# A change to a kernel

A Trainium2 kernel in Tile for eight cores. Each change is traced through the code before it is run; then its result is given, and at the end why.

## The inputs

From the reference program:

~~~python
kernel_name = 'mk_seq_postln_d1_jaxref_r4_c9e7ab'
_drawn_inputs = setup_float32
def setup_float32(seed: int=0):
    np.random.seed(seed)
    _w = jnp.asarray
    def _L0_attn_setup():
        import jax, jax.numpy as jnp
        import numpy as np
        B, T, D_MODEL, D_STATE = (8, 512, 256, 64)
        key = jax.random.key(0)
        ks = jax.random.split(key, 11)
        def lecun(k, shape):
            fan_in = shape[0]
            return jax.random.normal(k, shape, jnp.float32) / jnp.sqrt(jnp.float32(fan_in))
        return {'x': jax.random.normal(ks[0], (B, T, D_MODEL), jnp.float32), 'W_in': lecun(ks[1], (D_MODEL, D_STATE)), 'b_in': jnp.zeros((D_STATE,), jnp.float32), 'W_gate': lecun(ks[2], (D_MODEL, D_MODEL)), 'b_gate': jnp.zeros((D_MODEL,), jnp.float32), 'A': lecun(ks[3], (D_STATE, D_STATE)), 'Bm': lecun(ks[4], (D_STATE, D_STATE)), 'C': lecun(ks[5], (D_MODEL, D_STATE)), 'D': lecun(ks[6], (D_MODEL, D_STATE)), 'W_out': lecun(ks[7], (D_MODEL, D_MODEL)), 'b_out': jnp.zeros((D_MODEL,), jnp.float32)}
    _L0_attn_in = _L0_attn_setup()
    def _L0_ffn_setup():
        import jax, jax.numpy as jnp
        import numpy as np
        def _binarize(w):
            alpha = jax.lax.stop_gradient(jnp.mean(jnp.abs(w), axis=1, keepdims=True))
            bw = alpha * jnp.sign(w)
            return w + jax.lax.stop_gradient(bw - w)
        key = jax.random.key(0)
        k1, k2, k3, k4, k5 = jax.random.split(key, 5)
        D, H = (256, 1024)
        x = jax.random.normal(k1, (64, 196, D), dtype=jnp.float32)
        w1 = jax.random.normal(k2, (H, D), dtype=jnp.float32) * 0.02
        b1 = jax.random.normal(k3, (H,), dtype=jnp.float32) * 0.02
        w2 = jax.random.normal(k4, (D, H), dtype=jnp.float32) * 0.02
        b2 = jax.random.normal(k5, (D,), dtype=jnp.float32) * 0.02
        return {'x': x, 'w1': w1, 'b1': b1, 'w2': w2, 'b2': b2}
    _L0_ffn_in = _L0_ffn_setup()
    _d = {'L0_attn_x': _L0_attn_in['x'], 'L0_attn_W_in': _L0_attn_in['W_in'], 'L0_attn_b_in': _L0_attn_in['b_in'], 'L0_attn_W_gate': _L0_attn_in['W_gate'], 'L0_attn_b_gate': _L0_attn_in['b_gate'], 'L0_attn_A': _L0_attn_in['A'], 'L0_attn_Bm': _L0_attn_in['Bm'], 'L0_attn_C': _L0_attn_in['C'], 'L0_attn_D': _L0_attn_in['D'], 'L0_attn_W_out': _L0_attn_in['W_out'], 'L0_attn_b_out': _L0_attn_in['b_out'], 'L0_ffn_w1': _L0_ffn_in['w1'], 'L0_ffn_b1': _L0_ffn_in['b1'], 'L0_ffn_w2': _L0_ffn_in['w2'], 'L0_ffn_b2': _L0_ffn_in['b2']}
    _x0 = _d['L0_attn_x']
    _d['L0_attn_x'] = jax.random.normal(jax.random.fold_in(jax.random.key(0), 1), (2, 4096, 256), dtype=_x0.dtype)
    del _x0
    return _d
def setup_float32(seed=0):
    import zlib
    import numpy as np
    out = dict(_drawn_inputs(seed))
    spreads = {'L0_attn_b_in': (0.0, 0.52), 'L0_attn_b_gate': (0.0, 0.727), 'L0_attn_b_out': (0.0, 0.1)}
    factors = {'L0_ffn_b1': 8.0, 'L0_ffn_b2': 2.923}
    for name, (base, spread) in spreads.items():
        noise = np.random.default_rng([zlib.crc32(name.encode()), seed]).standard_normal(out[name].shape)
        drawn = base * np.exp(spread * noise) if base else spread * noise
        out[name] = jnp.asarray(drawn.astype(out[name].dtype))
    for name, factor in factors.items():
        out[name] = (out[name] * factor).astype(out[name].dtype)
    return out
def setup_inputs():
    return {k: jnp.asarray(v).astype(jnp.bfloat16) for k, v in setup_float32(0).items()}
~~~

## The kernel

This version passes the check below.

~~~python
import ml_dtypes
import numpy as np
import concourse.bass as bass
import concourse.tile as tile
from concourse import mybir
from concourse.libnrt import PhysicalAddress, logical_to_physical_core_id
from concourse.masks import make_identity
from concourse.replica_groups import get_dma_mask_from_physical
BF = mybir.dt.bfloat16
F16 = mybir.dt.float16
F32 = mybir.dt.float32
AF = mybir.ActivationFunctionType
OP = mybir.AluOpType
AX = mybir.AxisListType
NT = 1024
L = 8
C = 128
HC = 3
WARM = 18
HALF = 64
UC = HALF + HC
EPS = 1e-5
PAY = 0
TOL = 2.0 ** -7
BIG = 3e38
TINY = 2.0 ** -126
NDUMMY = 4
PIECES = tuple((i, i + 1) for i in range(L))
PO = (0, 1, 2, 0, 1, 3, 2, 0)
def input_shard_spec():
    return {}
def kernel(tc, ins, outs):
    nc = tc.nc
    x = ins["L0_attn_x"]
    xf = x[:, :, :].rearrange("b t d -> (b t) d")
    of = outs[0][:, :, :].rearrange("b t d -> (b t) d")
    pid = nc.sync.partition_id()
    live = np.ones(8, np.float32)
    live[[0, 4]] = 0.0
    mtab = nc.inline_tensor(np.repeat(live[:, None], 64, 1))
    hal = HC * L
    ht = np.zeros((8, hal, hal + L * UC), np.float32)
    ht[:, :, 0:hal] = live[:, None, None] * np.eye(hal)
    mr = np.ones((8, 2, L, UC), np.float32)
    mr[:, 0, :, 0:HC] = live[:, None, None]
    ht[:, 0:2, hal:] = mr.reshape(8, 2, L * UC)
    htab = nc.inline_tensor(ht.astype(ml_dtypes.bfloat16))
    ftab = nc.inline_tensor(-np.eye(8, 1, dtype=np.float32))
    with tc.sbuf_pool(name="k", bufs=1) as kp, tc.psum_pool(name="ps", bufs=1) as pp, \
            tc.sbuf_pool(name="wk", bufs=4) as wk, tc.manual_schedule():
        body(tc, nc, ins, xf, of, pid, ftab, mtab, htab, kp, pp, wk)
def body(tc, nc, ins, xf, of, pid, ftab, mtab, htab, kp, pp, wk):
    def rows(nme):
        return ins[nme][:, :].rearrange("(k p) s -> p k s", p=128)
    def sb(shape, name, dt=BF):
        return kp.tile(shape, dt, name=name)
    win = sb([128, 2, 64], "win")
    w1 = sb([128, 8, 256], "w1")
    bm = sb([64, 64], "bm")
    am = sb([64, 64], "am")
    nc.scalar.dma_start(out=win[:], in_=rows("L0_attn_W_in"))
    nc.scalar.dma_start(out=bm[:], in_=ins["L0_attn_Bm"][:, :])
    nc.scalar.dma_start(out=am[:], in_=ins["L0_attn_A"][:, :])
    hm_t = sb([HC * L, HC * L + L * UC], "hm_t")
    pid_a = nc.scalar.partition_id()
    nc.scalar.dma_start(out=hm_t[:], in_=htab[bass.ds(pid_a, 1), :, :].rearrange("o p q -> (o p) q"))
    hd = hm_t[:, 0:HC * L]
    mrow = hm_t[0:2, HC * L:].rearrange("p (j c) -> p j c", j=L)
    ident = sb([128, 128], "ident")
    make_identity(nc, ident[:])
    bsel = sb([128, 2], "bsel")
    nc.gpsimd.memset(bsel[:], 0.0)
    for hf in range(2):
        nc.gpsimd.dma_start(out=bsel[hf * 64:hf * 64 + 64, hf:hf + 1], in_=ins["L0_attn_b_in"][:].unsqueeze(1))
    mask = sb([64, 1], "mask", F32)
    xs = sb([128, L, 256], "xs")
    xh = sb([HC * L, 256], "xh")
    xsrc = xf[bass.ds(pid * NT, NT), :].rearrange("(p j) d -> p j d", p=128)
    hbase = ((pid + 7) % 8) * NT + (NT - HC * L)
    nc.sync.dma_start(out=xs[:, 6:8, :], in_=xsrc[:, 6:8, :])
    nc.sync.dma_start(out=xh[:], in_=xf[bass.ds(hbase, HC * L), :])
    nc.sync.dma_start(out=xs[:, 0:3, :], in_=xsrc[:, 0:3, :])
    nc.sync.dma_start(out=xs[:, 3:6, :], in_=xsrc[:, 3:6, :])
    wg = sb([128, 2, 256], "wg")
    cdr = sb([128, 2, 2, 64], "cdr")
    wo = sb([128, 2, 256], "wo")
    w2 = sb([128, 2, 1024], "w2")
    nc.sync.dma_start(out=mask[:], in_=mtab[bass.ds(pid, 1), :].rearrange("o p -> p o"))
    nc.sync.dma_start(out=w1[:], in_=rows("L0_ffn_w1"))
    nc.sync.dma_start(out=w2[:], in_=rows("L0_ffn_w2"))
    nc.sync.dma_start(out=wo[:], in_=rows("L0_attn_W_out"))
    first = sb([1, 1], "first", F32)
    nc.sync.dma_start(out=first[:], in_=ftab[bass.ds(pid, 1), :])
    brow = sb([10, 128], "brow")
    bb = sb([128, 512], "bb")
    nc.gpsimd.dma_start(out=brow[0:2, :], in_=ins["L0_attn_b_gate"][:].rearrange("(k p) -> k p", p=128))
    nc.gpsimd.dma_start(out=brow[2:10, :], in_=ins["L0_ffn_b1"][:].rearrange("(k p) -> k p", p=128))
    nc.gpsimd.dma_start(out=bb[:, 0:256], in_=ins["L0_attn_b_out"][:].unsqueeze(0).broadcast_to([128, 256]))
    nc.gpsimd.dma_start(out=bb[:, 256:512], in_=ins["L0_ffn_b2"][:].unsqueeze(0).broadcast_to([128, 256]))
    scr = sb([128, 512], "scr")
    nc.vector.memset(scr[:], 0.0)
    tiny = sb([128, 8], "tiny", F32)
    nc.scalar.activation(tiny[:, 0:1], scr[:, 0:1], AF.Gelu)
    nc.scalar.dma_start(out=wg[:], in_=rows("L0_attn_W_gate"))
    nc.scalar.dma_start(out=cdr[:, 0, :, :], in_=rows("L0_attn_C"))
    nc.scalar.dma_start(out=cdr[:, 1, :, :], in_=rows("L0_attn_D"))
    bd = sb([128, 2, 128], "bd")
    nc.vector.memset(bd[:], 0.0)
    wbz = sb([128, 2, 2, 128], "wbz")
    nc.vector.memset(wbz[:], 0.0)
    cdz = sb([128, 2, 2, 256], "cdz")
    winz = sb([128, 2, 2, 128], "winz")
    nc.vector.memset(winz[:], 0.0)
    ident2 = sb([128, 128], "ident2")
    nc.gpsimd.tensor_scalar(ident2[:], ident[:], 2.0, None, OP.mult)
    dd = sb([128, 16], "dd", F32)
    nc.vector.memset(dd[:], 0.0)
    swp = sb([128, 128], "swp", F16)
    nc.gpsimd.tensor_copy(swp[:, 0:64], ident[:, 64:128])
    nc.gpsimd.tensor_copy(swp[:, 64:128], ident[:, 0:64])
    mhalf = sb([128, 2], "mhalf", F32)
    nc.vector.memset(mhalf[:], -0.5)
    nc.gpsimd.memset(cdz[:], 0.0)
    warm = pp.tile([128, 512], F32, name="warm", tag="P3")
    def dummy(n):
        for _ in range(n):
            nc.tensor.matmul(warm[:], scr[:, 0:128], scr[:], start=True, stop=True)
    dummy(NDUMMY)
    winT = sb([64, 2, 128], "winT")
    pw = pp.tile([64, 2, 128], BF, name="pwin", tag="a0")
    for k in range(2):
        nc.tensor.transpose(pw[:, k, :], win[:, k, :], ident[:])
    nc.vector.tensor_copy(winT[:], pw[:])
    dummy(1)
    pwb = pp.tile([128, 2, 64], F32, name="pwb", tag="a1")
    for k in range(2):
        nc.tensor.matmul(pwb[:, k, :], winT[:, k, :], bm[:], start=(k == 0), stop=(k == 1), skip_group_check=True)
    for hf in range(2):
        nc.vector.tensor_copy(bd[hf * 64:hf * 64 + 64, 0, hf * 64:hf * 64 + 64], bm[:])
    dummy(1)
    brb = sb([2, 128], "brb")
    pbb = pp.tile([2, 128], F32, name="pbb", tag="P0")
    nc.tensor.matmul(pbb[:], bsel[:], bd[:, 0, :], start=True, stop=True)
    for hf in range(2):
        nc.vector.tensor_copy(wbz[:, hf, :, hf * 64:hf * 64 + 64], pwb[:])
    nc.vector.tensor_copy(brb[:], pbb[:])
    dummy(1)
    bi32 = sb([128, 1], "bi32", F32)
    for hf in range(2):
        nc.gpsimd.tensor_copy(bd[hf * 64:hf * 64 + 64, 1, hf * 64:hf * 64 + 64], am[:])
    for hf in range(2):
        nc.gpsimd.tensor_copy(winz[:, hf, :, hf * 64:hf * 64 + 64], win[:])
        nc.gpsimd.tensor_copy(bi32[hf * 64:hf * 64 + 64, :], bsel[hf * 64:hf * 64 + 64, hf:hf + 1])
    xT = sb([128, 2, L, C + HC], "xT")
    us = sb([128, L, UC], "us")
    hx = {}
    def xtr_pe(a, b):
        hx[a] = pp.tile([128, 2, b - a, 128], BF, name="ptx", tag={6: "a0", 0: "a1", 3: "P1"}[a])
        for k in range(2):
            for j in range(a, b):
                nc.tensor.transpose(hx[a][:, k, j - a, :], xs[:, j, k * 128:(k + 1) * 128], ident[:])
    def xtr_ev(a, b):
        nc.vector.tensor_copy(xT[:, :, a:b, HC:], hx[a][:])
    def umm(a, b, tag):
        pu = pp.tile([128, b - a, UC], F32, name="pu", tag=tag)
        for k in range(2):
            for hf in range(2):
                nc.tensor.matmul(pu[:], winz[:, hf, k, :], xT[:, k, a:b, hf * HALF:hf * HALF + UC],
                                 start=(k == 0 and hf == 0), stop=(k == 1 and hf == 1))
        nc.vector.tensor_scalar(us[:, a:b, :], pu[:], bi32[:], None, OP.add)
    def umask(a, b):
        nc.vector.tensor_scalar(us[0:64, a:b, 0:HC], us[0:64, a:b, 0:HC], mask[0:64, :], None, OP.mult)
    hw = [sb([128, L, HALF], f"h{q}", F16) for q in range(HC + 1)]
    hm = hw[HC]
    pvs = [None] * (HC + 1)
    pvb = None
    START = HC * L - WARM
    def PV(q, a):
        return pvb if q == 1 and a >= 3 else pvs[q]
    def vdir(q, a, b, first, tag=None):
        nonlocal pvb
        if first:
            tl = pp.tile([128, L, HALF], F32, name="pv", tag=tag or f"v{q % 2}")
            if tag:
                pvb = tl
            else:
                pvs[q] = tl
        o = PV(q, a)[:, a:b, :]
        for k in range(2):
            for hf in range(2):
                c0 = hf * HALF + q
                nc.tensor.matmul(o, wbz[:, hf, k, :], xT[:, k, a:b, c0:c0 + HALF], start=(first and k == 0 and hf == 0), stop=False, skip_group_check=True)
        nc.tensor.matmul(o, brb[:], mrow[:, a:b, q:q + HALF], start=False, stop=False, skip_group_check=True)
    def vmm(q, a, b, first):
        if first:
            pvs[q] = pp.tile([128, L, HALF], F32, name="pv", tag=f"v{q % 2}")
        nc.tensor.matmul(pvs[q][:, a:b, :], bd[:, 0, :], us[:, a:b, q:q + HALF], start=first, stop=False, skip_group_check=True)
    def step(s):
        q, j = s // L, s % L
        if s > START:
            prev = hw[(s - 1) // L][:, (s - 1) % L, :]
            nc.tensor.matmul(PV(q, j)[:, j, :], bd[:, 1, :], prev, start=False, stop=(j == L - 1), skip_group_check=True)
        nc.scalar.activation(hw[q][:, j, :], PV(q, j)[:, j, :], AF.Tanh)
    b32 = sb([128, 10], "b32", F32)
    cd = sb([128, 2, 2, 2, 64], "cd")
    woh = sb([128, 2, 256], "woh")
    tg = sb([128, 2, L, C], "tg")
    qx = sb([128, 2, L, C], "qx")
    x2b = sb([128, L, 256], "x2b")
    sw1T = sb([128, 2, 1024], "sw1T")
    bw2T = sb([128, 8, 256], "bw2T")
    junk = sb([128, 256], "junk")
    s1 = sb([128, 8, 256], "s1")
    s2 = sb([128, 2, 1024], "s2")
    a1 = sb([128, 8], "a1", F32)
    a2 = sb([128, 2, 4], "a2", F32)
    a2s = sb([128, 2], "a2s", F32)
    bbh = sb([128, 256], "bbh")
    Ps = [None] * 4
    def kw(tag):
        d = pp.tile([128, 512], F32, name="kw", tag=tag)
        nc.tensor.matmul(d[:], scr[:, 0:128], scr[:], start=True, stop=True)
    def f_bias():
        pbt = pp.tile([128, 10], BF, name="pbt", tag="a0")
        nc.tensor.transpose(pbt[:], brow[:], ident[0:10, 0:10])
        nc.vector.tensor_scalar(b32[:, 0:2], pbt[:, 0:2], 0.5, None, OP.mult)
        nc.vector.tensor_copy(b32[:, 2:10], pbt[:, 2:10])
    def f_cdup():
        for dup in range(2):
            nc.gpsimd.tensor_copy(cd[:, :, :, dup, :], cdr[:])
    def f_cd():
        pc = pp.tile([128, 2, 256], BF, name="pc", tag="a1")
        for i in range(2):
            for m in range(2):
                nc.tensor.transpose(pc[:, i, m * 128:m * 128 + 128], cd[:, i, m, :, :].rearrange("p a s -> p (a s)"), ident[:])
        for hf in range(2):
            nc.vector.tensor_copy(cdz[hf * 64:hf * 64 + 64, :, hf, :], pc[hf * 64:hf * 64 + 64, :, :])
    gt = {}
    def f_gate(g, m, k, tag):
        gs = slice(g * 4, g * 4 + 4)
        if k == 0:
            gt[g, m] = pp.tile([128, 4, C], F32, name="pg", tag=tag)
        nc.tensor.matmul(gt[g, m][:], wg[:, k, m * 128:m * 128 + 128], xT[:, k, gs, HC:], start=(k == 0), stop=(k == 1))
    def f_gact(g, m, h):
        js = slice(g * 4 + h * 2, g * 4 + h * 2 + 2)
        nc.scalar.activation(tg[:, m, js, :], gt[g, m][:, h * 2:h * 2 + 2, :], AF.Tanh, bias=b32[:, m:m + 1], scale=0.5)
    tm = sb([128, 2, L, C], "tm")
    def f_qx(g, m):
        gs = slice(g * 4, g * 4 + 4)
        nc.vector.tensor_scalar(tm[:, m, gs, :], tg[:, m, gs, :], -1.0, 1.0, OP.mult, OP.add)
        nc.gpsimd.tensor_tensor(qx[:, m, gs, :], tm[:, m, gs, :], xT[:, m, gs, HC:], OP.mult)
    def f_x2b(j):
        nc.gpsimd.tensor_tensor(x2b[:, j, :], xs[:, j, :], bbh[:], OP.add)
    def f_woh():
        nc.gpsimd.tensor_scalar(woh[:], wo[:], 0.5, None, OP.mult)
    def f_P(p):
        Ps[p] = pp.tile([128, 2, 2, 128], F32, name="P", tag=f"P{p}")
        for m in range(2):
            for hf in range(2):
                nc.tensor.matmul(Ps[p][:, m, :, hf * 64:hf * 64 + 64], cdz[:, 1, hf, m * 128:m * 128 + 128],
                                 us[:, 2 * p:2 * p + 2, HC:], start=(m == 0 and hf == 0), stop=False, skip_group_check=True)
    def f_sgn1():
        nc.vector.tensor_scalar(s1[:], w1[:], -TINY, TINY, OP.max, OP.min)
    def f_sgn2():
        nc.vector.tensor_scalar(s2[:], w2[:], BIG, 1.0, OP.mult, OP.min)
    def f_abs1s(t):
        nc.scalar.activation(junk[:], w1[:, t, :], AF.Abs, scale=1.0 / 256, accum_out=a1[:, t:t + 1])
    def f_abs2(k, t):
        nc.scalar.activation(junk[:], w2[:, k, t * 256:t * 256 + 256], AF.Abs, scale=1.0 / 1024, accum_out=a2[:, k, t:t + 1])
    def f_abs2v(t):
        nc.vector.tensor_reduce(a2[:, 1, t:t + 1], w2[:, 1, t * 256:t * 256 + 256], AX.X, OP.add, apply_absolute_value=True)
    def f_a2(k):
        nc.vector.tensor_reduce(a2s[:, k:k + 1], a2[:, k, :], AX.X, OP.add)
        if k == 1:
            nc.vector.tensor_scalar(a2s[:, 1:2], a2s[:, 1:2], 1.0 / 1024, None, OP.mult)
    def f_scale2(k):
        nc.vector.tensor_scalar(s2[:, k, :], s2[:, k, :], -1.0, a2s[:, k:k + 1], OP.max, OP.mult)
    w1p = {}
    def f_w1T(k, hh, tag):
        pw = pp.tile([128, 4, 128], BF, name="pw", tag=tag)
        for t in range(4):
            nc.tensor.transpose(pw[:, t, :], s1[:, hh * 4 + t, k * 128:k * 128 + 128], ident[:])
        w1p[k, hh] = pw
    def f_w1e(k, hh):
        nc.vector.tensor_scalar(sw1T[:, k, hh * 512:hh * 512 + 512].rearrange("p (t f) -> p t f", t=4), w1p[k, hh][:],
                                1.0 / TINY, None, OP.mult)
    def f_w2T(k, hh, tag):
        pw = pp.tile([128, 4, 128], BF, name="pw", tag=tag)
        for t in range(4):
            nc.tensor.transpose(pw[:, t, :], s2[:, k, (hh * 4 + t) * 128:(hh * 4 + t) * 128 + 128], ident[:])
        w1p[2 + k, hh] = pw
    def f_w2e(k, hh):
        nc.vector.tensor_copy(bw2T[:, hh * 4:hh * 4 + 4, k * 128:k * 128 + 128], w1p[2 + k, hh][:])
    def f_bb():
        nc.gpsimd.tensor_scalar(bbh[:], bb[:, 0:256], 0.5, None, OP.mult)
    fill = {s: [] for s in range(START, (HC + 1) * L)}
    def at(s, f, *a):
        fill[START + s].append(lambda: f(*a))
    for t, s in enumerate((4, 5, 6, 7, 8)):
        at(s, f_abs1s, t)
    gl = [(0, 0, 7), (0, 1, 9), (1, 0, 11), (1, 1, 14)]
    for i, (g, m, s) in enumerate(gl):
        for k in range(2):
            at(s + k, f_gate, g, m, k, ("P1", "P2")[i % 2])
            at(s + 2 + k, f_gact, g, m, k)
    at(1, vdir, 1, 0, 3, True)
    at(1, f_sgn1)
    at(2, vdir, 1, 3, 6, True, "P3")
    at(2, f_cdup)
    at(3, vdir, 1, 6, 8, False)
    at(3, f_bb)
    at(3, f_bias)
    at(4, umm, 3, 6, "P0")
    at(5, umm, 6, 8, "P2")
    at(6, umm, 0, 3, "P0")
    at(6, umask, 0, 8)
    at(8, f_cd)
    at(8, f_sgn2)
    at(9, vmm, 2, 0, 8, True)
    at(10, f_w1T, 0, 0, "a0")
    at(10, f_w1e, 0, 0)
    for j in range(4):
        at(11 + j, f_abs2v, j)
    at(12, f_w1T, 1, 0, "a1")
    at(11, f_qx, 0, 0)
    at(12, f_w1e, 1, 0)
    at(13, f_P, 0)
    at(13, f_qx, 0, 1)
    at(13, vmm, 3, 0, 8, True)
    at(14, f_w1T, 0, 1, "a0")
    at(14, f_w1e, 0, 1)
    at(15, f_abs2, 0, 0)
    at(14, f_a2, 1)
    at(15, f_P, 3)
    at(15, f_woh)
    at(15, f_scale2, 1)
    at(15, f_qx, 1, 0)
    at(16, f_P, 1)
    at(17, f_w1T, 1, 1, "a1")
    at(17, f_w1e, 1, 1)
    for j in range(4):
        at((3, 4, 5, 6)[j], f_x2b, j)
    x1 = sb([128, L, 256], "x1")
    x1b = sb([128, L, 256], "x1b")
    x1T = sb([128, 2, L, 128], "x1T")
    evs = [sb([128, 8, (b - a) * 256 + (4 if a == PAY else 0)], f"ev{a}") for a, b in PIECES]
    T = {"n": 0}
    def stats(srcs):
        n = len(srcs)
        st = wk.tile([128, 2, 6], F32, name="st")
        mv = wk.tile([128, 2, 2], F32, name="mv")
        rs = wk.tile([128, 2], F32, name="rs")
        for i in range(n):
            nc.vector.bn_stats(st[:, i, :], srcs[i])
        for i in range(n):
            nc.vector.bn_aggr(mv[:, i, :], st[:, i, :])
        nc.vector.tensor_scalar(rs[:, 0:n], mv[:, 0:n, 1], EPS, None, OP.add)
        nc.gpsimd.tensor_tensor(rs[:, 0:n], rs[:, 0:n], mhalf[:, 0:n], OP.pow)
        return mv, rs
    def negb(mv, rs, n):
        nb = wk.tile([128, 2], F32, name="nb")
        nc.vector.scalar_tensor_tensor(nb[:, 0:n], mv[:, 0:n, 0], -1.0, rs[:, 0:n], OP.mult, OP.mult)
        return nb
    def norms(dsts, srcs, mv, rs, eng, nb=None):
        n = len(srcs)
        if eng is nc.scalar and nb is None:
            nb = negb(mv, rs, n)
        for i in range(n):
            if eng is nc.vector:
                nc.vector.tensor_scalar(dsts[i], srcs[i], mv[:, i, 0:1], rs[:, i:i + 1], OP.subtract, OP.mult)
            else:
                nc.scalar.activation(dsts[i], srcs[i], AF.Identity, bias=nb[:, i:i + 1], scale=rs[:, i:i + 1])
    def S1(p):
        j = 2 * p
        for m in range(2):
            for hf in range(2):
                nc.tensor.matmul(Ps[p][:, m, :, hf * 64:hf * 64 + 64], cdz[:, 0, hf, m * 128:m * 128 + 128],
                                 hm[:, j:j + 2, :], start=False, stop=(m == 1 and hf == 1), skip_group_check=True)
    def E1(p):
        e = wk.tile([128, 2, 2, 128], BF, name="e")
        nc.vector.scalar_tensor_tensor(e[:], tg[:, :, 2 * p:2 * p + 2, :], 1.0, Ps[p][:], OP.add, OP.mult)
        T["e", p] = e
    def E2(p, eng=None):
        (eng or nc.vector).tensor_tensor(T["e", p][:], T["e", p][:], qx[:, :, 2 * p:2 * p + 2, :], OP.add)
    r0 = {}
    def S1t(i):
        for m in range(2):
            for hf in range(2):
                nc.tensor.matmul(Ps[0][:, m, i, hf * 64:hf * 64 + 64], cdz[:, 0, hf, m * 128:m * 128 + 128],
                                 hm[:, i, :], start=False, stop=(i == 1 and m == 1 and hf == 1), skip_group_check=True)
    def E1t(i):
        if i == 0:
            T["e", 0] = wk.tile([128, 2, 2, 128], BF, name="e")
        nc.vector.scalar_tensor_tensor(T["e", 0][:, :, i, :], tg[:, :, i, :], 1.0, Ps[0][:, :, i, :], OP.add, OP.mult)
    def S2x(i):
        if i == 0:
            r0[0] = pp.tile([128, 2, 256], F32, name="r0", tag="v0")
        nc.tensor.matmul(PR(i), ident2[:], x2b[:, i, :], start=(i == 0), stop=False, skip_group_check=True)
        for k in range(2):
            nc.tensor.matmul(PR(i), qx[:, k, i, :], woh[:, k, :], start=False, stop=False, skip_group_check=True)
    def S2e(i):
        for k in range(2):
            nc.tensor.matmul(PR(i), T["e", 0][:, k, i, :], woh[:, k, :], start=False, stop=(i == 1 and k == 1), skip_group_check=True)
    def PR(j):
        if j < 2:
            return r0[0][:, j, :]
        return Ps[j // 2][:, j % 2, :, :].rearrange("p a b -> p (a b)")
    def S2r(p, i):
        pr = PR(2 * p + i)
        nc.tensor.matmul(pr, ident2[:], x2b[:, 2 * p + i, :], start=(i == 0), stop=False, skip_group_check=True)
        for k in range(2):
            nc.tensor.matmul(pr, T["e", p][:, k, i, :], woh[:, k, :], start=False, stop=(i == 1 and k == 1), skip_group_check=True)
    def S2s(p):
        T["s1", p] = stats([PR(2 * p), PR(2 * p + 1)])
    def S2(p):
        S2r(p, 0)
        S2r(p, 1)
        S2s(p)
    def S3(p, eng, nb=None):
        norms([x1[:, 2 * p, :], x1[:, 2 * p + 1, :]], [PR(2 * p), PR(2 * p + 1)], *T["s1", p], eng, nb)
    def S3b(j):
        nc.gpsimd.tensor_tensor(x1b[:, j, :], x1[:, j, :], bb[:, 256:512], OP.add)
    def S4(p, ev, tag="v0"):
        px = pp.tile([128, 2, 2, 128], BF, name="px", tag=tag)
        for i in range(2):
            for k in range(2):
                nc.tensor.transpose(px[:, k, i, :], x1[:, 2 * p + i, k * 128:k * 128 + 128], ident[:])
        ev(x1T[:, :, 2 * p:2 * p + 2, :], px[:])
    def S4t(j, ev, tag):
        px = pp.tile([128, 2, 128], BF, name="px", tag=tag)
        for k in range(2):
            nc.tensor.transpose(px[:, k, :], x1[:, j, k * 128:k * 128 + 128], ident[:])
        ev(x1T[:, :, j, :], px[:])
    def F1(i, t):
        a, b = PIECES[i]
        if t == 0:
            T["ge", i] = wk.tile([128, 8, 2, 128], BF, name="ge", bufs=3)
        ph = pp.tile([128, b - a, 128], F32, name="ph", tag=("a0", "a1", "v1")[T["n"] % 3])
        T["n"] += 1
        for k in range(2):
            nc.tensor.matmul(ph[:], sw1T[:, k, t * 128:t * 128 + 128], x1T[:, k, a:b, :], start=(k == 0), stop=(k == 1))
        nc.scalar.activation(T["ge", i][:, t, 0:b - a, :], ph[:], AF.Gelu, bias=b32[:, 2 + t:3 + t], scale=a1[:, t:t + 1])
    def F2(i, t):
        a, b = PIECES[i]
        if t == 0:
            T["po", i] = pp.tile([128, 2, 256], F32, name="po", tag=f"P{PO[i]}")
            for j in range(a, b):
                nc.tensor.matmul(T["po", i][:, j - a, :], ident[:], x1b[:, j, :], start=(j == a), stop=False, skip_group_check=True)
        for j in range(a, b):
            nc.tensor.matmul(T["po", i][:, j - a, :], T["ge", i][:, t, j - a, :], bw2T[:, t, :],
                             start=False, stop=(t == 7), skip_group_check=True)
    def F3s(i):
        a, b = PIECES[i]
        T["s2", i] = stats([T["po", i][:, j - a, :] for j in range(a, b)])
    def F3(i, eng=None):
        a, b = PIECES[i]
        src = [T["po", i][:, j - a, :] for j in range(a, b)]
        norms([evs[i][:, 0, k * 256:k * 256 + 256] for k in range(b - a)], src, *T["s2", i], eng or nc.vector)
    root0 = pid == 0
    def send(cc, i):
        a, b = PIECES[i]
        ev = evs[i]
        for arm in tc.SwitchCoreId([mybir.EngineType.Pool], n=128):
            r = arm.logical % 8
            def phys(rank):
                return logical_to_physical_core_id(arm.logical - r + rank, arm.node_id_4)
            root = phys(0)
            pa = PhysicalAddress.from_phys(root)
            if r == 0:
                cc.wait_entry_barrier(synchronizes=[ev[:]])
                tot = sum(bin(get_dma_mask_from_physical(phys(s), root)).count("1") for s in range(1, 8))
                cc.wait_inc(cc.sems[i], tot, acquire=[ev[:]])
            else:
                cc.remote_dma(ev[:, r, :], ev[:, 0, :], remote_sem=cc.sems[i], pid=pa.pnc, routing_id=pa.rid,
                              dma_engine_mask=get_dma_mask_from_physical(int(arm) % 128, root))
        dst = of.rearrange("(s p j) d -> p s (j d)", s=8, p=128)[:, :, a * 256:b * 256]
        nc.sync.dma_start(out=dst, in_=ev[:, :, 0:(b - a) * 256], cond=root0)
    pay = evs[[a for a, b in PIECES].index(PAY)][:, :, -4:].bitcast(F16)
    nc.gpsimd.memset(pay, 0.0)
    gap = sb([128, HALF - 1], "gap", F16)
    sw = sb([128, 8], "sw", F16)
    dm = sb([128, 1], "dm", BF)
    flag = sb([1, 1], "flag", F32)
    flagi = sb([1, 1], "flagi", mybir.dt.int32)
    def boundary():
        nc.gpsimd.tensor_tensor(gap[:], hw[HC - 1][:, L - 1, 1:HALF], hm[:, L - 1, 0:HALF - 1], OP.subtract)
        nc.gpsimd.tensor_copy(pay[:, 0, 1:2], hm[:, L - 1, HALF - 1:HALF])
        nc.gpsimd.tensor_copy(pay[:, 0, 2:3], hw[HC - 1][:, L - 1, 0:1])
    def boundary_max():
        nc.vector.tensor_reduce(pay[:, 0, 0:1], gap[:], AX.X, OP.max, apply_absolute_value=True)
    def verdict_a():
        psw = pp.tile([128, 8], F32, name="psw", tag="v0")
        nc.tensor.matmul(psw[:], swp[:], pay[:, :, 2], start=True, stop=True)
        nc.vector.tensor_copy(dd[:, 0:8], pay[:, :, 0])
        nc.vector.tensor_tensor(dd[0:64, 8:16], pay[0:64, :, 1], psw[0:64, :], OP.subtract)
        for a, b in ((0, 3), (4, 7)):
            nc.vector.tensor_tensor(dd[64:128, 8 + a:8 + b], pay[64:128, a:b, 1], psw[64:128, a + 1:b + 1], OP.subtract)
        nc.vector.tensor_reduce(dm[:], dd[:], AX.X, OP.max, apply_absolute_value=True)
    def verdict_b():
        pdm = pp.tile([1, 128], BF, name="pdm", tag="v0")
        nc.tensor.transpose(pdm[:], dm[:], ident[:])
        nc.vector.tensor_reduce(flag[:], pdm[:], AX.X, OP.max)
        nc.vector.tensor_scalar(flag[:], flag[:], TOL, None, OP.is_le)
        nc.vector.tensor_scalar(flag[:], flag[:], -1.0, first[:], OP.add, OP.mult)
        nc.vector.tensor_copy(flagi[:], flag[:])
    def exact():
        xq = sb([128, 2, 256], "xq")
        xqT = sb([128, 2, 2, 128], "xqT")
        uq = sb([128, 128], "uq")
        hq = sb([128, 129], "hq", F16)
        tq = sb([128, 2, 128], "tq")
        eq = sb([128, 2, 128], "eq")
        mq = sb([128, 2, 128], "mq")
        xb = sb([128, 256], "xb")
        y1 = sb([128, 256], "y1")
        y1T = sb([128, 2, 128], "y1T")
        gq = sb([128, 8, 128], "gq")
        yo = sb([128, 2, 256], "yo")
        sq = sb([128, 6], "sq", F32)
        vq = sb([128, 2], "vq", F32)
        rq = sb([128, 1], "rq", F32)
        def ln(dst, src):
            nc.vector.bn_stats(sq[:], src)
            nc.vector.bn_aggr(vq[:], sq[:])
            nc.vector.tensor_scalar(rq[:], vq[:, 1:2], EPS, None, OP.add)
            nc.gpsimd.tensor_tensor(rq[:], rq[:], mhalf[:, 0:1], OP.pow)
            nc.vector.tensor_scalar(dst, src, vq[:, 0:1], rq[:], OP.subtract, OP.mult)
        nc.vector.memset(hq[:], 0.0)
        with tc.For_i(0, 4096, 128) as i:
            for hf in range(2):
                nc.sync.dma_start(out=xq[:, hf, :], in_=xf[bass.ds(i + hf * 4096, 128), :])
            px = pp.tile([128, 2, 2, 128], BF, name="qpx", tag="a0")
            for k in range(2):
                for hf in range(2):
                    nc.tensor.transpose(px[:, k, hf, :], xq[:, hf, k * 128:k * 128 + 128], ident[:])
            nc.vector.tensor_copy(xqT[:], px[:])
            pu = pp.tile([128, 128], F32, name="qpu", tag="a1")
            for k in range(2):
                for hf in range(2):
                    nc.tensor.matmul(pu[:], winz[:, hf, k, :], xqT[:, k, hf, :],
                                     start=(k == 0 and hf == 0), stop=(k == 1 and hf == 1))
            nc.vector.tensor_scalar(uq[:], pu[:], bi32[:], None, OP.add)
            pv = pp.tile([128, 128], F32, name="qpv", tag="v0")
            nc.tensor.matmul(pv[:], bd[:, 0, :], uq[:], start=True, stop=False, skip_group_check=True)
            for t in range(128):
                nc.tensor.matmul(pv[:, t:t + 1], bd[:, 1, :], hq[:, t:t + 1], start=False, stop=(t == 127), skip_group_check=True)
                nc.scalar.activation(hq[:, t + 1:t + 2], pv[:, t:t + 1], AF.Tanh)
            for hf in range(2):
                pg = pp.tile([128, 2, 128], F32, name="qpg", tag="P0")
                pd = pp.tile([128, 2, 128], F32, name="qpd", tag="P1")
                for m in range(2):
                    ms = slice(m * 128, m * 128 + 128)
                    for k in range(2):
                        nc.tensor.matmul(pg[:, m, :], wg[:, k, ms], xqT[:, k, hf, :], start=(k == 0), stop=(k == 1))
                    nc.scalar.activation(tq[:, m, :], pg[:, m, :], AF.Tanh, bias=b32[:, m:m + 1], scale=0.5)
                    nc.tensor.matmul(pd[:, m, :], cdz[:, 1, hf, ms], uq[:], start=True, stop=False)
                    nc.tensor.matmul(pd[:, m, :], cdz[:, 0, hf, ms], hq[:, 1:129], start=False, stop=True)
                nc.vector.scalar_tensor_tensor(eq[:], tq[:], 1.0, pd[:], OP.add, OP.mult)
                nc.vector.scalar_tensor_tensor(mq[:], tq[:], -1.0, xqT[:, :, hf, :], OP.add, OP.mult)
                nc.vector.tensor_tensor(eq[:], eq[:], mq[:], OP.subtract)
                nc.vector.tensor_tensor(xb[:], xq[:, hf, :], bbh[:], OP.add)
                pr = pp.tile([128, 256], F32, name="qpr", tag="P2")
                nc.tensor.matmul(pr[:], ident2[:], xb[:], start=True, stop=False)
                for k in range(2):
                    nc.tensor.matmul(pr[:], eq[:, k, :], woh[:, k, :], start=False, stop=(k == 1))
                ln(y1[:], pr[:])
                py = pp.tile([128, 2, 128], BF, name="qpy", tag="a0")
                for k in range(2):
                    nc.tensor.transpose(py[:, k, :], y1[:, k * 128:k * 128 + 128], ident[:])
                nc.vector.tensor_copy(y1T[:], py[:])
                for t in range(8):
                    ph = pp.tile([128, 128], F32, name="qph", tag=("v1", "P3")[t % 2])
                    for k in range(2):
                        nc.tensor.matmul(ph[:], sw1T[:, k, t * 128:t * 128 + 128], y1T[:, k, :], start=(k == 0), stop=(k == 1))
                    nc.scalar.activation(gq[:, t, :], ph[:], AF.Gelu, bias=b32[:, 2 + t:3 + t], scale=a1[:, t:t + 1])
                nc.vector.tensor_tensor(xb[:], y1[:], bb[:, 256:512], OP.add)
                po = pp.tile([128, 256], F32, name="qpo", tag="P2")
                nc.tensor.matmul(po[:], ident[:], xb[:], start=True, stop=False)
                for t in range(8):
                    nc.tensor.matmul(po[:], gq[:, t, :], bw2T[:, t, :], start=False, stop=(t == 7))
                ln(yo[:, hf, :], po[:])
                nc.sync.dma_start(out=of[bass.ds(i + hf * 4096, 128), :], in_=yo[:, hf, :])
            nc.vector.tensor_copy(hq[:, 0:1], hq[:, 128:129])
    xtr_pe(6, 8)
    xtr_ev(6, 8)
    phx = pp.tile([128, 2, HC * L], BF, name="phx", tag="P2")
    for k in range(2):
        nc.tensor.transpose(phx[:, k, :], xh[:, k * 128:(k + 1) * 128], hd)
    nc.vector.tensor_copy(xT[:, :, :, 0:HC], phx[:].rearrange("p k (c j) -> p k j c", j=L))
    xtr_pe(0, 3)
    xtr_ev(0, 3)
    vdir(0, 6, 8, True)
    xtr_pe(3, 6)
    xtr_ev(3, 6)
    for s in range(START, HC * L):
        step(s)
        for f in fill[s]:
            f()
    NP = len(PIECES)
    with tc.collective(replica_groups=[list(range(8))], shared_outs=[e[:] for e in evs], sems=NP) as cc:
        ffn = [[("F1", 0, t)] for t in range(8)]
        for i in range(1, NP + 1):
            for t in range(8):
                ffn.append(([("F1", i, t)] if i < NP else []) + [("F2", i - 1, t)])
        ffn.append([])
        for i in range(NP):
            end = 8 * (i + 2) - 1
            ffn[end].append(("F3s", i))
            late = end + 3 if i < NP - 2 else end
            ffn[late] += [("F3", i), ("S", i)]
        def run(n):
            for _ in range(n):
                for it in ffn.pop(0) if ffn else ():
                    if it[0] == "F1":
                        F1(*it[1:])
                    elif it[0] == "F2":
                        F2(*it[1:])
                    elif it[0] == "F3s":
                        F3s(it[1])
                    elif it[0] == "F3":
                        F3(it[1], nc.scalar if it[1] == NP - 2 else nc.vector)
                    else:
                        send(cc, it[1])
        base = HC * L
        AC, VC = nc.scalar.copy, nc.vector.tensor_copy
        step(base)
        f_abs2(0, 1)
        f_P(2)
        f_qx(1, 1)
        step(base + 1)
        f_abs2(0, 2)
        S1t(0)
        E1t(0)
        S2x(0)
        step(base + 2)
        f_abs2(0, 3)
        S1t(1)
        E1t(1)
        f_w2T(1, 0, "a0")
        f_w2e(1, 0)
        step(base + 3)
        f_abs1s(5)
        S2e(0)
        s0 = stats([PR(0)])
        S2x(1)
        step(base + 4)
        f_abs1s(6)
        S2e(1)
        s1_ = stats([PR(1)])
        f_w2T(1, 1, "a1")
        f_a2(0)
        f_scale2(0)
        norms([x1[:, 0, :]], [PR(0)], *s0, nc.vector)
        f_w2e(1, 1)
        S1(1)
        step(base + 5)
        f_abs1s(7)
        norms([x1[:, 1, :]], [PR(1)], *s1_, nc.vector)
        f_w2T(0, 0, "a0")
        step(base + 6)
        f_w2T(0, 1, "a1")
        E1(1)
        S1(2)
        step(base + 7)
        S4t(0, AC, "P0")
        f_w2e(0, 0)
        f_w2e(0, 1)
        E2(1)
        S4t(1, AC, "P0")
        S3b(0)
        for j in range(4, 8):
            f_x2b(j)
        boundary()
        S1(3)
        run(2)
        S2r(1, 0)
        S2r(1, 1)
        S2s(1)
        run(6)
        S3b(1)
        E1(2)
        E2(2, nc.gpsimd)
        run(1)
        S3(1, nc.vector)
        boundary_max()
        E1(3)
        run(2)
        S4(1, VC)
        run(4)
        S3b(2)
        S3b(3)
        E2(3, nc.gpsimd)
        S2r(2, 0)
        S2r(2, 1)
        S2s(2)
        run(4)
        S3(2, nc.vector)
        S3b(4)
        S3b(5)
        run(4)
        S2r(3, 0)
        S2r(3, 1)
        S2s(3)
        run(2)
        S4(2, VC)
        run(4)
        S3(3, nc.vector)
        run(4)
        S3b(6)
        S3b(7)
        run(4)
        S4(3, VC)
        while len(ffn) > 14:
            run(1)
        verdict_a()
        while ffn:
            run(1)
        verdict_b()
    with tc.If(nc.values_load(flagi[:], min_val=0, max_val=1) != 0):
        exact()
~~~

## The check

Each version is built for the chip and then run in the instruction-level simulator with its race detector on. The run must end, and the outputs must be finite and agree with the reference within bounds. A version can fail by a data race, a semaphore race, a deadlock, NaN or inf, wrong values, a read of memory that it has not written, or a refusal by the build. The simulator fills memory that was never written with NaN and refuses most reads of bytes that still belong to an earlier tile. Tile gives a tile its slot at its first write; tiles of one tag take their slots in the order in which the code first writes them, while other ready work may be reordered; a deadlock over slots is found when the kernel is built. The race detector takes semaphore waits and drains, with what follows from them, as order. Queue order serves between TensorE's matmuls and transposes, except in the row-tile case below; on another engine it does not order a compute instruction's write after an earlier compute instruction's read, whatever the distance. It also counts as data races, when nothing orders them, two engines on one PSUM bank and 32-partition quadrant, reads included; two matmuls from different row tiles of one tiling mode into one bank and quadrant; and two Pool instructions in which different Q7 cores both read or both write the same 16 partitions, the cores being counted from each operand's start partition. A wait on an engine's compute instruction covers its earlier compute instructions. Most reads of SBUF or PSUM bytes last written under another tensor's name are refused, padding included.

## Change 1, to the kernel above

~~~diff
--- before.py
+++ after.py
@@ -23,7 +23,6 @@
 PAY = 0
 TOL = 2.0 ** -7
 BIG = 3e38
-TINY = 2.0 ** -126
 NDUMMY = 4
 PIECES = tuple((i, i + 1) for i in range(L))
 PO = (0, 1, 2, 0, 1, 3, 2, 0)
@@ -252,17 +251,18 @@
     def f_x2b(j):
         nc.gpsimd.tensor_tensor(x2b[:, j, :], xs[:, j, :], bbh[:], OP.add)
     def f_woh():
-        nc.gpsimd.tensor_scalar(woh[:], wo[:], 0.5, None, OP.mult)
+        nc.vector.tensor_scalar(woh[:], wo[:], 0.5, None, OP.mult)
     def f_P(p):
         Ps[p] = pp.tile([128, 2, 2, 128], F32, name="P", tag=f"P{p}")
         for m in range(2):
             for hf in range(2):
                 nc.tensor.matmul(Ps[p][:, m, :, hf * 64:hf * 64 + 64], cdz[:, 1, hf, m * 128:m * 128 + 128],
                                  us[:, 2 * p:2 * p + 2, HC:], start=(m == 0 and hf == 0), stop=False, skip_group_check=True)
-    def f_sgn1():
-        nc.vector.tensor_scalar(s1[:], w1[:], -TINY, TINY, OP.max, OP.min)
-    def f_sgn2():
-        nc.vector.tensor_scalar(s2[:], w2[:], BIG, 1.0, OP.mult, OP.min)
+    def f_sgn(dst, src):
+        nc.vector.tensor_scalar(dst, src, BIG, 1.0, OP.mult, OP.min)
+    def f_scale1(a, b):
+        for t in range(a, b):
+            nc.vector.tensor_scalar(s1[:, t, :], s1[:, t, :], -1.0, a1[:, t:t + 1], OP.max, OP.mult)
     def f_abs1s(t):
         nc.scalar.activation(junk[:], w1[:, t, :], AF.Abs, scale=1.0 / 256, accum_out=a1[:, t:t + 1])
     def f_abs2(k, t):
@@ -282,8 +282,7 @@
             nc.tensor.transpose(pw[:, t, :], s1[:, hh * 4 + t, k * 128:k * 128 + 128], ident[:])
         w1p[k, hh] = pw
     def f_w1e(k, hh):
-        nc.vector.tensor_scalar(sw1T[:, k, hh * 512:hh * 512 + 512].rearrange("p (t f) -> p t f", t=4), w1p[k, hh][:],
-                                1.0 / TINY, None, OP.mult)
+        nc.vector.tensor_copy(sw1T[:, k, hh * 512:hh * 512 + 512].rearrange("p (t f) -> p t f", t=4), w1p[k, hh][:])
     def f_w2T(k, hh, tag):
         pw = pp.tile([128, 4, 128], BF, name="pw", tag=tag)
         for t in range(4):
@@ -292,19 +291,21 @@
     def f_w2e(k, hh):
         nc.vector.tensor_copy(bw2T[:, hh * 4:hh * 4 + 4, k * 128:k * 128 + 128], w1p[2 + k, hh][:])
     def f_bb():
-        nc.gpsimd.tensor_scalar(bbh[:], bb[:, 0:256], 0.5, None, OP.mult)
+        nc.vector.tensor_scalar(bbh[:], bb[:, 0:256], 0.5, None, OP.mult)
     fill = {s: [] for s in range(START, (HC + 1) * L)}
     def at(s, f, *a):
         fill[START + s].append(lambda: f(*a))
-    for t, s in enumerate((4, 5, 6, 7, 8)):
+    for t, s in enumerate((4, 5, 6, 7, 8, 13, 14, 15)):
         at(s, f_abs1s, t)
-    gl = [(0, 0, 7), (0, 1, 9), (1, 0, 11), (1, 1, 14)]
-    for i, (g, m, s) in enumerate(gl):
+    gl = [(0, 0, 7, 9), (0, 1, 9, 11), (1, 0, 12, 16)]
+    for i, (g, m, s, z) in enumerate(gl):
         for k in range(2):
             at(s + k, f_gate, g, m, k, ("P1", "P2")[i % 2])
-            at(s + 2 + k, f_gact, g, m, k)
+            at(z + k, f_gact, g, m, k)
+    for k in range(2):
+        at(14 + k, f_gate, 1, 1, k, "P2")
     at(1, vdir, 1, 0, 3, True)
-    at(1, f_sgn1)
+    at(1, f_sgn, s1[:], w1[:])
     at(2, vdir, 1, 3, 6, True, "P3")
     at(2, f_cdup)
     at(3, vdir, 1, 6, 8, False)
@@ -315,29 +316,27 @@
     at(6, umm, 0, 3, "P0")
     at(6, umask, 0, 8)
     at(8, f_cd)
-    at(8, f_sgn2)
+    at(8, f_scale1, 0, 4)
     at(9, vmm, 2, 0, 8, True)
     at(10, f_w1T, 0, 0, "a0")
     at(10, f_w1e, 0, 0)
+    at(10, f_sgn, s2[:], w2[:])
     for j in range(4):
         at(11 + j, f_abs2v, j)
-    at(12, f_w1T, 1, 0, "a1")
+    at(11, f_w1T, 1, 0, "a1")
     at(11, f_qx, 0, 0)
-    at(12, f_w1e, 1, 0)
+    at(11, f_w1e, 1, 0)
     at(13, f_P, 0)
     at(13, f_qx, 0, 1)
     at(13, vmm, 3, 0, 8, True)
-    at(14, f_w1T, 0, 1, "a0")
-    at(14, f_w1e, 0, 1)
-    at(15, f_abs2, 0, 0)
     at(14, f_a2, 1)
-    at(15, f_P, 3)
     at(15, f_woh)
+    at(15, f_scale1, 4, 8)
     at(15, f_scale2, 1)
-    at(15, f_qx, 1, 0)
-    at(16, f_P, 1)
-    at(17, f_w1T, 1, 1, "a1")
-    at(17, f_w1e, 1, 1)
+    at(16, f_P, 3)
+    at(16, f_qx, 1, 0)
+    at(17, f_w1T, 0, 1, "a0")
+    at(17, f_w1e, 0, 1)
     for j in range(4):
         at((3, 4, 5, 6)[j], f_x2b, j)
     x1 = sb([128, L, 256], "x1")
@@ -393,17 +392,16 @@
             T["e", 0] = wk.tile([128, 2, 2, 128], BF, name="e")
         nc.vector.scalar_tensor_tensor(T["e", 0][:, :, i, :], tg[:, :, i, :], 1.0, Ps[0][:, :, i, :], OP.add, OP.mult)
     def S2x(i):
-        if i == 0:
-            r0[0] = pp.tile([128, 2, 256], F32, name="r0", tag="v0")
-        nc.tensor.matmul(PR(i), ident2[:], x2b[:, i, :], start=(i == 0), stop=False, skip_group_check=True)
-        for k in range(2):
-            nc.tensor.matmul(PR(i), qx[:, k, i, :], woh[:, k, :], start=False, stop=False, skip_group_check=True)
+        r0[i] = pp.tile([128, 256], F32, name="r0", tag=("v0", "P0")[i])
+        nc.tensor.matmul(PR(i), ident2[:], x2b[:, i, :], start=True, stop=False)
+        for k in range(2):
+            nc.tensor.matmul(PR(i), qx[:, k, i, :], woh[:, k, :], start=False, stop=False)
     def S2e(i):
         for k in range(2):
-            nc.tensor.matmul(PR(i), T["e", 0][:, k, i, :], woh[:, k, :], start=False, stop=(i == 1 and k == 1), skip_group_check=True)
+            nc.tensor.matmul(PR(i), T["e", 0][:, k, i, :], woh[:, k, :], start=False, stop=(k == 1))
     def PR(j):
         if j < 2:
-            return r0[0][:, j, :]
+            return r0[j][:]
         return Ps[j // 2][:, j % 2, :, :].rearrange("p a b -> p (a b)")
     def S2r(p, i):
         pr = PR(2 * p + i)
@@ -439,7 +437,7 @@
         T["n"] += 1
         for k in range(2):
             nc.tensor.matmul(ph[:], sw1T[:, k, t * 128:t * 128 + 128], x1T[:, k, a:b, :], start=(k == 0), stop=(k == 1))
-        nc.scalar.activation(T["ge", i][:, t, 0:b - a, :], ph[:], AF.Gelu, bias=b32[:, 2 + t:3 + t], scale=a1[:, t:t + 1])
+        nc.scalar.activation(T["ge", i][:, t, 0:b - a, :], ph[:], AF.Gelu, bias=b32[:, 2 + t:3 + t])
     def F2(i, t):
         a, b = PIECES[i]
         if t == 0:
@@ -572,7 +570,7 @@
                     ph = pp.tile([128, 128], F32, name="qph", tag=("v1", "P3")[t % 2])
                     for k in range(2):
                         nc.tensor.matmul(ph[:], sw1T[:, k, t * 128:t * 128 + 128], y1T[:, k, :], start=(k == 0), stop=(k == 1))
-                    nc.scalar.activation(gq[:, t, :], ph[:], AF.Gelu, bias=b32[:, 2 + t:3 + t], scale=a1[:, t:t + 1])
+                    nc.scalar.activation(gq[:, t, :], ph[:], AF.Gelu, bias=b32[:, 2 + t:3 + t])
                 nc.vector.tensor_tensor(xb[:], y1[:], bb[:, 256:512], OP.add)
                 po = pp.tile([128, 256], F32, name="qpo", tag="P2")
                 nc.tensor.matmul(po[:], ident[:], xb[:], start=True, stop=False)
@@ -624,59 +622,64 @@
         base = HC * L
         AC, VC = nc.scalar.copy, nc.vector.tensor_copy
         step(base)
-        f_abs2(0, 1)
-        f_P(2)
-        f_qx(1, 1)
+        f_gact(1, 1, 0)
+        f_P(1)
         step(base + 1)
-        f_abs2(0, 2)
+        f_gact(1, 1, 1)
         S1t(0)
         E1t(0)
         S2x(0)
         step(base + 2)
-        f_abs2(0, 3)
+        f_abs2(0, 0)
         S1t(1)
         E1t(1)
-        f_w2T(1, 0, "a0")
-        f_w2e(1, 0)
+        f_w1T(1, 1, "a1")
         step(base + 3)
-        f_abs1s(5)
+        f_abs2(0, 1)
+        f_P(2)
         S2e(0)
         s0 = stats([PR(0)])
+        f_w1e(1, 1)
+        step(base + 4)
+        f_abs2(0, 2)
         S2x(1)
-        step(base + 4)
-        f_abs1s(6)
         S2e(1)
         s1_ = stats([PR(1)])
+        f_w2T(1, 0, "a0")
+        step(base + 5)
+        f_abs2(0, 3)
+        norms([x1[:, 0, :]], [PR(0)], *s0, nc.vector)
+        S1(1)
         f_w2T(1, 1, "a1")
+        step(base + 6)
+        f_w2e(1, 0)
+        norms([x1[:, 1, :]], [PR(1)], *s1_, nc.vector)
+        f_w2e(1, 1)
+        f_qx(1, 1)
+        S1(2)
+        step(base + 7)
+        S4t(0, AC, "v0")
         f_a2(0)
         f_scale2(0)
-        norms([x1[:, 0, :]], [PR(0)], *s0, nc.vector)
-        f_w2e(1, 1)
-        S1(1)
-        step(base + 5)
-        f_abs1s(7)
-        norms([x1[:, 1, :]], [PR(1)], *s1_, nc.vector)
-        f_w2T(0, 0, "a0")
-        step(base + 6)
-        f_w2T(0, 1, "a1")
+        S4t(1, AC, "P0")
         E1(1)
-        S1(2)
-        step(base + 7)
-        S4t(0, AC, "P0")
-        f_w2e(0, 0)
-        f_w2e(0, 1)
         E2(1)
-        S4t(1, AC, "P0")
         S3b(0)
         for j in range(4, 8):
             f_x2b(j)
         boundary()
         S1(3)
         run(2)
+        f_w2T(0, 0, "v0")
+        f_w2e(0, 0)
+        run(2)
+        f_w2T(0, 1, "v0")
+        f_w2e(0, 1)
         S2r(1, 0)
         S2r(1, 1)
         S2s(1)
-        run(6)
+        run(2)
+        run(2)
         S3b(1)
         E1(2)
         E2(2, nc.gpsimd)
~~~

### Trace

1. Diff by hunk.
   - `TINY` is deleted.
   - `f_woh` and `f_bb` move from Pool to Vector.
   - `f_sgn` replaces `f_sgn1` and `f_sgn2`. `f_scale1` is new: it scales `s1` in place by `a1`.
   - `f_w1e` becomes a plain copy from PSUM.
   - `f_abs1s` for t=5,6,7 moves to fill offsets 13, 14, 15.
   - `gl` gains a fourth field `z`, the offset of `f_gact`. Gate (1,1) is issued at 14, 15, with its activations at `base` and `base+1`.
   - The offsets of sign, scale, `f_w1T`, `f_P`, `f_qx` and `f_w2T` shift.
   - `r0` splits into two tiles, tags v0 and P0.
   - `scale=a1` leaves both Gelu calls.
   - The collective prologue is re-ordered over tags a0, a1, v0, P0, P1 and P2.

2. Names. Does a use of `TINY` survive? Its only uses were in `f_sgn1` and in the old `f_w1e`, and both are replaced. `f_sgn` is called with `s1[:], w1[:]` at 1 and `s2[:], w2[:]` at 10, so no dangling name remains.

3. Arithmetic of the sign. `w1` is about 0.02 in size, and 0.02 × 3e38 = 6e36, which bf16 holds. `min 1.0` leaves +1 or a large negative number, and `f_scale1` then takes `max -1.0` and multiplies by alpha. Row `t*128+p` of `w1` sits at `s1[p, t, :]`, and `a1[p, t]` is its mean magnitude, so the transposed `sw1T` carries alpha. Dropping `scale=a1` from both Gelu calls matches this.

4. Order of `a1`. `f_scale1(0,4)` at 8 reads columns 0 to 3, written at 4 to 7. `f_scale1(4,8)` at 15 reads columns 4 to 7; column 7 is written at 15 too, but its `at` call comes first in the list. `f_w1T(0,1)` at 17 and `f_w1T(1,1)` at `base+2` come after that. For `s2`, the sign is at 10, `f_abs2v` at 11 to 14, `f_a2(1)` at 14 after the last of them, and `f_scale2(1)` at 15. Each value has its producer earlier in the code.

5. Gate slots. START = 24 - 18 = 6, so offset s runs at step 6+s, and offsets 0 to 17 are steps 6 to 23. P1 holds gate (0,0) at offsets 7, 8, activated at 9, 10; then gate (1,0) at 12, 13, activated at 16, 17; then `f_P(1)` at `base` = 24. P2 holds gate (0,1) at 9, 10, activated at 11, 12; then gate (1,1) at 14, 15, activated at 24, 25; then `f_P(2)` at `base+3`. Each slot's last reader is written before the next tile's first write, so no slot cycle appears.

6. Readers of `tg`. `f_gact` writes `js = slice(g * 4 + h * 2, g * 4 + h * 2 + 2)`, half a group per call, and `at(z + k, f_gact, g, m, k)` passes k as h. `f_qx` reads the whole group: `tg[:, m, gs, :]` with `gs = slice(g * 4, g * 4 + 4)`. By hand:
   - (0,0): halves at 9 and 10; `f_qx` at 11, after both.
   - (0,1): halves at 11 and 12; `f_qx` at 13, after both.
   - (1,0): z = 16, so `tg[:, 0, 4:6]` is written at 16 and `tg[:, 0, 6:8]` at 17. `at(16, f_qx, 1, 0)` reads `tg[:, 0, 4:8]` at 16.
   - (1,1): halves at steps 24 and 25; `f_qx(1,1)` after `step(base + 6)`, after both.

7. Can anything else fill `tg[:, 0, 6:8]` before step 22? `tg` is allocated by `sb`, with its own slot, and nothing clears it. Its only writer is `f_gact`, and the two j positions belong to g=1, h=1 alone. That call sits in `fill[23]`, one step later, after `step(23)`. The context is `tc.manual_schedule()`, and in the traced program the read precedes the write in any case. A dependency taken from that order makes the later activation wait for the read, not the reverse. Before the change, the halves were at 13 and 14 with `f_qx(1,0)` at 15; z went to 16 while `f_qx` moved only to 16. So Vector's `tensor_scalar` into `tm[:, 0, 4:8, :]` reads 2 × 128 never-written columns on all 128 partitions. These hold the NaN fill.

8. What follows from it. Pool multiplies that `tm` into `qx[:, 0, 6:8]`, and nothing computes group (1,0) again. `E2(3)` adds it into `e` for j = 6, 7, so the NaN would pass on to the projection, the LayerNorm and pieces 6 and 7. The first event is the read itself.

9. Remaining PSUM places. `r0[1]` takes P0 at `base+4`; the last reader of `Ps[0]` is `E1t(1)` at `base+2`. `S4t(1, AC, "P0")` follows the `norms` at `base+6`. On v0, `r0[0]` is last read by the `norms` at `base+5`; then come `S4t(0)`, `f_w2T(0,0)` with `f_w2e(0,0)`, and `f_w2T(0,1)` with its copy. On a0, `f_w2T(1,0)` at `base+4` follows `f_w1e(0,1)`; on a1, `f_w2T(1,1)` at `base+5` follows `f_w1e(1,1)` at `base+3`. These tags are handed over cleanly.

10. `bw2T` and new operands. `F2(0,0)` is entry 8 of `ffn`; four `run(2)` calls consume entries 0 to 7, and both k=0 copies precede it. The k=0 scale comes after all four `f_abs2(0, t)`, at `base+2` to `base+5`. `f_woh` and `f_bb` on Vector work from SBUF to SBUF, and `f_w1e` has one PSUM input, within the Trainium skill's limit of one PSUM tensor input per Vector instruction.

11. Weighing. The fault in steps 6 and 7 is fixed by program order and holds on every schedule; no other place produced a failure. The forecast is that the version fails at step 22, where `f_qx(1, 0)` reads `tg[:, 0, 6:8]` before any write. NaN in later tiles would be its consequence, so the class is a read of unwritten memory, with NaN as the nearest alternative label.

Verdict before the run: it reads memory that it has not written, or goes out of bounds (chance of passing: 3 in 100).

### Result

The version read memory that it had not written, or went out of bounds.

~~~text
concourse.bass_interp.WorkerFailure: Worker process crashed during simulation: 1 (exit code 1), 2 (exit code 1), 3 (exit code 1), 4 (exit code 1), 5 (exit code 1), 6 (exit code 1), 7 (exit code 1), 8 (exit code 1)
Worker 1 raised RuntimeError: Attempt to read data for sbuf tensor tg_217 (id: 45) accessed memory that's partially uninitialized
(The other workers' errors are in this exception's `raised`, and on stderr.)
~~~

## Trying a fix

Steps 6 and 7 found this fault. The message's partially uninitialized `tg_217` is `tg`, whose columns `tg[:, 0, 6:8]` are unwritten when `f_qx(1, 0)` reads them at offset 16. The repair must place that read after both activations, keeping z = 16.

~~~diff
--- before.py
+++ after.py
@@ -335,5 +335,5 @@
     at(15, f_scale2, 1)
     at(16, f_P, 3)
-    at(16, f_qx, 1, 0)
+    at(17, f_qx, 1, 0)
     at(17, f_w1T, 0, 1, "a0")
     at(17, f_w1e, 0, 1)
~~~

At offset 17 the `f_gact` of group (1, 0), half 1, is registered by the `gl` loop before `f_qx`, so both halves are written first. The first use of this part of `qx` is `E2(2)`, much later. No slot or space total changes. The remaining risk is a fault hidden behind the first one: `a1` is now rounded into the bf16 weights, and the prologue's PSUM order is new. A recount of both found nothing wrong. Chance of passing: 88 in 100.

The patched version passed the check.

The pass confirms that both halves of group (1,0) are now written before the whole-group read, and no hidden fault showed; the patched version was not run on a chip. The patch cures the fault. It gives up only the place of `f_qx(1, 0)` one step earlier, and keeps z = 16 and the rest of the change. Moving z back to 15 would also put both halves before a read at offset 16, untested.

## Why change 1 failed

The deciding rule comes from the check: most reads of an SBUF tensor, Vector's `tensor_scalar` here among them, may not touch bytes that were never written. In a hand-written schedule, outside a loop, a later write in the code cannot supply an earlier read; it can only be ordered behind it.

The kernel before the change was protected by its offsets: both halves were activated by 14, and `f_qx(1, 0)` came at 15.

A chip would be harmed as well: the code would compute `qx[:, 0, 6:8]` from whatever `tg` held, and nothing recomputes it (not run).

The trace in hindsight. Step 6 decided it, with the halves of (1,0) at 16 and 17 against the whole-group read at 16, and step 7 showed that no other writer fills the second half in time. The patched version's pass bears out, for the simulator, the slot hand-overs of steps 5 and 9 and the ordering of `a1` and `bw2T` in steps 4 and 10. The NaN spread in step 8 stays not run, because the read was refused first.

To carry over. When a producer split into halves is postponed in a hand-written schedule, check that every consumer reading the whole range comes after the last half, not merely after the first.
